# A change to a kernel

A Trainium2 kernel in Tile. Each change is traced through the code before it is run; then its result is given, and at the end why.

## The kernel

This version passes the check below. Parts that the changes do not touch are left out, as marked.

~~~python
from contextlib import ExitStack
import numpy as np
import concourse.bass as bass
import concourse.tile as tile
from concourse import mybir
from concourse._compat import with_exitstack
F32 = mybir.dt.float32
I32 = mybir.dt.int32
AF = mybir.ActivationFunctionType
ALU = mybir.AluOpType
AX = mybir.AxisListType
PSUM = bass.MemoryType.PSUM
DRAM = bass.MemoryType.DRAM
EngineType = mybir.EngineType
ORDERED = {EngineType.PE, EngineType.DVE, EngineType.Activation, EngineType.Pool, EngineType.SP}
P = 128
W = 256
HEADS = 4
DH = 32
NREL = 23
SCALE = DH ** -0.5
NEG = -1.0e30
NPAIR = 16
XC = 131
XW = 272
DEN_LOW, DEN_HIGH = 1.0e-24, 1.0e36
def host_constants():
# ... lines 28 to 41 left out
    hot = np.zeros((HEADS, 32, 64), np.float32)
# ... lines 43 to 53 left out
    for e in range(2):
        keep[:, 6 * e : 6 * e + 6, e, 0] = 1.0
        keep[:, 12:18, e, 0] = 1.0
        keep[:, 18 + e, e, 1] = 1.0
    sel = np.zeros((4, 32, P), np.float32)
    for ch in range(P):
        sel[:, ch % 8, ch] = 1.0
    return {
        "c_ident": ident,
        "c_sel": sel.reshape(P, P),
        "c_gavg": gavg,
        "c_kb": kb.reshape(P, 60),
        "c_flag": flag.reshape(2, 4 * NPAIR, 32),
        "c_hot": hot.reshape(P, 64),
        "c_keep": keep.reshape(P, 4),
    }
class Norms:
    def __init__(self, nc, glob, small, gavg, ns):
        self.nc, self.glob, self.small, self.gavg, self.ns = nc, glob, small, gavg, ns
    def new(self, name, tag):
        return self.glob.tile([P, self.ns * 4, 6], F32, tag=tag, name=name)
    def chunk(self, st, n, t):
        for c in range(t.shape[1] // 2):
            self.nc.vector.bn_stats(
                st[:, n + c, :], t[:, 2 * c : 2 * c + 2, :].rearrange("p a w -> p (a w)")
            )
    def group(self, st, ps_pool, name):
        nc, glob, small, gavg = self.nc, self.glob, self.small, self.gavg
        mv = small.tile([P, 2], F32, tag="mv", name=f"mv_{name}")
        nc.vector.bn_aggr(mv, st.rearrange("p n k -> p (n k)"))
        pm = ps_pool.tile([P, 512], F32, tag="pj", name=f"pm_{name}")
        nc.tensor.matmul(pm[:, 0:1], gavg, mv[:, 0:1], start=True, stop=True)
        mean = glob.tile([P, 1], F32, tag=f"mean_{name}", name=f"mean_{name}")
        nc.vector.tensor_copy(mean, pm[:, 0:1])
        d = small.tile([P, 1], F32, tag="d", name=f"d_{name}")
        nc.vector.tensor_sub(d, mv[:, 0:1], mean)
        q = small.tile([P, 1], F32, tag="q", name=f"q_{name}")
        nc.vector.tensor_mul(q, d, d)
        nc.vector.tensor_add(q, q, mv[:, 1:2])
        pv = ps_pool.tile([P, 512], F32, tag="pj", name=f"pv_{name}")
        nc.tensor.matmul(pv[:, 0:1], gavg, q, start=True, stop=True)
        v = small.tile([P, 1], F32, tag="v", name=f"v_{name}")
        nc.vector.tensor_scalar(v, pv[:, 0:1], 1e-5, None, ALU.add)
        sd = small.tile([P, 1], F32, tag="sd", name=f"sd_{name}")
        nc.scalar.activation(sd, v, AF.Sqrt)
        r0 = small.tile([P, 1], F32, tag="r0", name=f"r0_{name}")
# ... lines 100 to 103 left out
        rstd = glob.tile([P, 1], F32, tag=f"rstd_{name}", name=f"rstd_{name}")
        nc.vector.reciprocal(rstd, r0)
        return mean, rstd
def attention_fast(tc, io, x1_d, norm, st_x, st_y, tags, ends):
    nc = tc.nc
    x = io["x"]
    NB, _, H, _ = x.shape
    NS = H // 8
    NU = 2 * NB * NS
    with ExitStack() as l0:
        cst = l0.enter_context(tc.tile_pool(name="f_cst", bufs=1))
        ps_pj = l0.enter_context(tc.tile_pool(name="f_pj", bufs=4, space=PSUM))
        ps_s = l0.enter_context(tc.tile_pool(name="f_s", bufs=1, space=PSUM))
        def cload(name, src, shape):
            t = cst.tile(shape, F32, tag=f"f_{name}", name=f"f_{name}")
            nc.sync.dma_start(t, src)
            return t
        wqkvT = cload("wqkvT", io["w_qkvT"], [P, 3 * P])
        woT = cload("woT", io["w_outT"], [P, P])
        hot = cload("hot", io["c_hot"], [P, 64])
        keep = cload("keep", io["c_keep"], [P, 4])
        wq_s = cst.tile([P, P], F32, tag="f_wq_s", name="f_wq_s")
        nc.scalar.mul(wq_s, wqkvT[:, 0:P], SCALE)
        wkT = wqkvT[:, P : 2 * P]
        wvT = wqkvT[:, 2 * P : 3 * P]
        xn = [cst.tile([P, 2, 2, XC, 6], F32, tag=f"f_xn{i}", name=f"f_xn{i}") for i in range(2)]
        kt = [
            [cst.tile([P, 2, XC, 6], F32, tag=f"f_kt{r}{i}", name=f"f_kt{r}{i}") for i in range(2)]
            for r in range(2)
        ]
        vt = cst.tile([P, NPAIR, HEADS, 2, 33], F32, tag="f_vt", name="f_vt")
        sc = [ps_s.tile([P, 512], F32, tag=f"s{h}", name=f"f_s{h}") for h in range(HEADS)]
        xq = cst.tile([P, 4, 4, 4, 2 * NPAIR], F32, tag="f_xq", name="f_xq")
        wb = cst.tile([P, 4, 4, HEADS, 32], F32, tag="f_wb", name="f_wb")
        for i in range(2):
            nc.gpsimd.memset(xn[i], 0.0)
            for r in range(2):
                nc.gpsimd.memset(kt[r][i], 0.0)
        nc.gpsimd.memset(vt, 0.0)
        for c in range(2):
            nc.gpsimd.memset(vt[64 * c : 64 * c + 64, :, :, c, 32:33], 1.0)
        nc.gpsimd.memset(wb, 0.0)
        with ExitStack() as setup:
            sp = setup.enter_context(tc.tile_pool(name="f_setup", bufs=6))
            wq_nat = sp.tile([P, P], F32, tag="wq_nat", name="f_wq_nat", bufs=1)
            nc.sync.dma_start(wq_nat, io["w_q"])
            relT = sp.tile([P, 2 * NREL], F32, tag="relT", name="f_relT", bufs=1)
            nc.sync.dma_start(relT, io["relT"])
            g_rel = sp.tile([P, HEADS, 2 * NREL], F32, tag="g_rel", name="f_g_rel", bufs=1)
            for h in range(HEADS):
                pg = ps_pj.tile([P, 512], F32, tag="pj", name=f"f_pg_{h}")
# ... lines 155 to 168 left out
            for s in range(NS):
                t = sp.tile([P, 8, W], F32, tag="sx", name=f"f_sx_0_{s}")
                nc.sync.dma_start(t, x[0, :, 8 * s : 8 * s + 8, :])
                norm.chunk(st_x[0], 4 * s, t)
        rawp = l0.enter_context(tc.tile_pool(name="f_raw", bufs=4))
        x1p = l0.enter_context(tc.tile_pool(name="f_x1", bufs=2))
        wk = l0.enter_context(tc.tile_pool(name="f_wk", bufs=2))
        raws, norms, qs, cfs, pts, ots, rcs, ons, x1s = ({} for _ in range(9))
        def stats_chunk(b, c):
            t = rawp.tile([P, 4, W], F32, tag="sx", name=f"f_sx_{b}_{c}", bufs=2)
            nc.sync.dma_start(t, x[b, :, 4 * c : 4 * c + 4, :])
            norm.chunk(st_x[b], 2 * c, t)
        def load_rows(k):
            b, s = divmod(k, NS)
            t = rawp.tile([P, 10, W], F32, tag="raw", name=f"f_raw_{k}")
            n = min(10, H - 8 * s)
            nc.sync.dma_start(t[:, 0:n, :], x[b, :, 8 * s : 8 * s + n, :])
            raws[k] = t
        def normalise(k):
            b, s = divmod(k, NS)
            if s == 0:
                norms[b] = norm.group(st_x[b], ps_pj, f"x{b}")
                st_y[b] = norm.new(f"st_y{b}", tags[(2 * b + 2) % 3])
                if b + 1 < NB:
                    st_x[b + 1] = norm.new(f"st_x{b + 1}", tags[(2 * b + 1) % 3])
            mean, rstd = norms[b]
            cur, prev = xn[k % 2], xn[(k + 1) % 2]
            cells = cur.rearrange("p r c j i -> p (r c) j i")
            if s == 0:
                nc.gpsimd.memset(cells[:, :, :, 0:1], 0.0)
                lo = 0
            else:
                nc.gpsimd.tensor_copy(
                    cells[:, :, :, 0:2], prev.rearrange("p r c j i -> p (r c) j i")[:, :, :, 4:6]
                )
                lo = 1
            hi = min(10, H - 8 * s) // 2
            rows = raws[k].rearrange("p (i r) (j c) -> p c r j i", r=2, c=2)
            for c in range(2):
                nc.vector.tensor_scalar(
                    cur[:, :, c, 1:129, 1 + lo : 1 + hi], rows[:, c, :, :, lo:hi], mean, rstd,
                    ALU.subtract, ALU.mult,
                )
            if hi < 5:
                nc.gpsimd.memset(cells[:, :, :, 1 + hi : 6], 0.0)
        def by_place(k, columns):
            cells = xn[k % 2].rearrange("p r c j i -> p (r c) j i")[:, :, 1:129, 1:5]
            for t2 in columns:
                nc.gpsimd.tensor_copy(xq[:, t2], cells.rearrange("p a (m b) i -> p b i a m", b=4)[:, t2])
        def old_keys(u):
            k, r = divmod(u, 2)
            if k % NS > 0:
                nc.gpsimd.tensor_copy(kt[r][k % 2][:, :, :, 0:2], kt[r][(k + 1) % 2][:, :, :, 4:6])
        def keys(u):
            k, r = divmod(u, 2)
            s = k % NS
            cur, xt = kt[r][k % 2], xn[k % 2]
            def part(c, lo, hi):
                n = hi - lo
                pk = ps_pj.tile([P, 512], F32, tag="pj", name=f"f_pk_{u}_{c}_{lo}")
                nc.tensor.matmul(
                    pk[:, : n * P], wkT, xt[:, r, c, 1:129, lo:hi], start=True, stop=True
                )
                nc.scalar.copy(
                    cur[:, c, 1:129, lo:hi], pk[:, : n * P].rearrange("p (j i) -> p j i", i=n)
                )
            parts = [(c, 0, 2) for c in range(2)] if s == 0 else []
            return [lambda p=p: part(*p) for p in parts + [(c, 2, 6) for c in range(2)]]
        def queries(u):
            k, r = divmod(u, 2)
            q = wk.tile([P, 2, 512], F32, tag="q", name=f"f_q_{u}")
            qs[u] = q
            def part(c):
                pq = ps_pj.tile([P, 512], F32, tag="pj", name=f"f_pq_{u}_{c}")
                nc.tensor.matmul(
                    pq, wq_s, xn[k % 2][:, r, c, 1:129, 1:5], start=True, stop=True
                )
                nc.scalar.copy(q[:, c, :], pq)
            return [lambda c=c: part(c) for c in range(2)]
        def coefficients(k, t2):
            if t2 == 0:
                cfs[k] = wk.tile([P, 4, NPAIR, 2, 4, 4], F32, tag="cf", name=f"f_cf_{k}")
            cf = cfs[k].rearrange("p a n e b t -> p e b t (a n)")
            bank = []
            def part(t1):
                if t1 == 0:
                    bank.append(ps_pj.tile([P, 512], F32, tag="pj", name=f"f_pa_{k}_{t2}"))
                pa = bank[0]
                nc.tensor.matmul(
                    pa[:, P * t1 : P * t1 + P], wb[:, t2, t1].rearrange("p h x -> p (h x)"),
                    xq[:, t2, t1].rearrange("p a m -> p (a m)"), start=True, stop=True,
                )
                if t1 == 3:
                    by_e = pa.rearrange("p (t m e) -> p e t m", t=4, e=2)
                    nc.scalar.activation(
                        cf[:, 0, t2], by_e[:, 0], AF.Identity, bias=keep[:, 1:2], scale=keep[:, 0:1]
                    )
                    nc.vector.tensor_scalar(
                        cf[:, 1, t2], by_e[:, 1], keep[:, 2:3], keep[:, 3:4], ALU.mult, ALU.add
                    )
            return [lambda t=t: part(t) for t in range(4)]
        def values(u, j):
            k, r = divmod(u, 2)
            xt = xn[k % 2].rearrange("p r c j i -> p r c (j i)")
            bank = []
            def part(n):
                if n == 0:
                    bank.append(ps_pj.tile([P, 512], F32, tag="pj", name=f"f_pv_{u}_{j}"))
                pv = bank[0]
                for c in range(2):
                    o = 48 * (4 * j + n)
                    nc.tensor.matmul(
                        pv[64 * c : 64 * c + 64, P * n : P * n + P], xt[:, r, c, o : o + 64], wvT,
                        start=True, stop=True,
                    )
                if n == 3:
                    for c in range(2):
                        rows = slice(64 * c, 64 * c + 64)
                        (nc.vector.tensor_copy if c else nc.scalar.copy)(
                            vt[rows, 4 * j : 4 * j + 4, :, c, 0:32],
                            pv[rows].rearrange("p (n h d) -> p n h d", n=4, h=HEADS),
                        )
            return [lambda n=n: part(n) for n in range(4)]
        def biases(u):
            k, r = divmod(u, 2)
            for h in range(HEADS):
                rows = slice(32 * h, 32 * h + 32)
                for c in range(2):
                    nc.tensor.matmul(
                        sc[h][64 * c : 64 * c + 64, :], hot[rows, :],
                        cfs[k].rearrange("p a n e b t -> p a (n e b t)")[rows, 2 * r + c],
                        start=True, stop=False, skip_group_check=True,
                    )
        def scores(u, half):
            k, r = divmod(u, 2)
            keys_k = kt[r][k % 2].rearrange("p c j i -> p c (j i)")
            for n in range(8 * half, 8 * half + 8):
                for h in range(HEADS):
                    rows = slice(32 * h, 32 * h + 32)
                    for c in range(2):
                        nc.tensor.matmul(
                            sc[h][64 * c : 64 * c + 64, 32 * n : 32 * n + 32],
                            keys_k[rows, c, 48 * n : 48 * n + 64], qs[u][rows, c, 32 * n : 32 * n + 32],
                            start=False, stop=n == NPAIR - 1, skip_group_check=True,
                        )
            if half:
                pts[u] = wk.tile([P, HEADS, 512], F32, tag="p", name=f"f_p_{u}", bufs=1)
                for h in range(HEADS):
                    nc.scalar.activation(pts[u][:, h], sc[h], AF.Exp)
        def attend(u):
            p = pts.pop(u)
            ons[0] = on = wk.tile([P, 2, NPAIR, 32], F32, tag="on", name=f"f_on_{u}", bufs=1)
            k, r = divmod(u, 2)
            if r == 0:
                rcs[0] = wk.tile([P, 2, NPAIR, 2, 1], F32, tag="rc", name=f"f_rc_{k}")
            for lo, hi in ((0, 6), (6, 11), (11, NPAIR)):
                bank = ps_pj.tile([P, 512], F32, tag="pj", name=f"f_o_{u}_{lo}")
                po = bank[:, 0 : 66 * (hi - lo)].rearrange("p (n c d) -> p n c d", c=2, d=33)
                for n in range(lo, hi):
                    for h in range(HEADS):
                        nc.tensor.matmul(
                            po[32 * h : 32 * h + 32, n - lo], p[:, h, 32 * n : 32 * n + 32],
                            vt[:, n, h], start=True, stop=True,
                        )
                rc = rcs[0][:, r, lo:hi]
                nc.vector.reciprocal(rc, po[:, :, :, 32:33])
                nc.vector.tensor_tensor(
                    on[:, :, lo:hi].rearrange("p c n d -> p n c d"), po[:, :, :, 0:32],
                    rc.to_broadcast([P, hi - lo, 2, 32]), ALU.mult,
                )
        def turn(u):
            k, r = divmod(u, 2)
            on = ons[0]
            for c in range(2):
                ot = wk.tile([P, 512], F32, tag=f"ot{c}", name=f"f_ot_{u}_{c}", bufs=1)
                nc.vector.transpose(ot, on[:, c].rearrange("p n d -> p (n d)"))
                ots[u, c] = ot
            if r == 1:
                flat = rcs[0].rearrange("p a b c d -> p (a b c d)")
                ok = wk.tile([P, 4 * NPAIR], F32, tag="ok", name=f"f_ok_{k}")
                nc.vector.tensor_scalar(ok, flat, 1.0 / DEN_HIGH, None, ALU.is_ge)
                nc.vector.scalar_tensor_tensor(ok, flat, 1.0 / DEN_LOW, ok, ALU.is_le, ALU.mult)
                nc.vector.tensor_reduce(ends[:, k : k + 1], ok, AX.X, ALU.min)
        def project(u):
            k, r = divmod(u, 2)
            b, s = divmod(k, NS)
            x1s[u] = x1 = x1p.tile([P, 4, W], F32, tag="x1", name=f"f_x1_{u}")
            for c in range(2):
                py = ps_pj.tile([P, 512], F32, tag="pj", name=f"f_py_{u}_{c}")
                nc.tensor.matmul(py, woT, ots.pop((u, c)), start=True, stop=True)
                nc.vector.tensor_tensor(
                    x1[:, :, c:W:2], py.rearrange("p (m t) -> p t m", t=4), raws[k][:, r:8:2, c:W:2],
                    ALU.add,
                )
            nc.sync.dma_start(x1_d[b][s][:, r:8:2, :], x1)
            if r == 1:
                del raws[k]
        def result_stats(u):
            k, r = divmod(u, 2)
            norm.chunk(st_y[k // NS], 4 * (k % NS) + 2 * r, x1s.pop(u))
        def emit(parts):
            for f in parts:
                f()
        load_rows(0)
        load_rows(1)
        with tc.manual_schedule(engines=ORDERED):
            normalise(0)
            by_place(0, range(4))
            emit(keys(0) + queries(0))
            for t2 in range(4):
                emit(coefficients(0, t2))
            for u in range(NU + 1):
                k, r = divmod(u, 2)
                b, s = divmod(k, NS)
                if u == NU:
                    project(u - 1)
                    result_stats(u - 1)
                    break
                later, more = u + 1 < NU, k + 1 < NB * NS
                if r == 0:
                    if k + 2 < NB * NS:
                        load_rows(k + 2)
                    if more:
                        normalise(k + 1)
                if more:
                    by_place(k + 1, (2 * r, 2 * r + 1))
                if later:
                    old_keys(u + 1)
                biases(u)
                scores(u, 0)
                for j in range(4):
                    emit(values(u, j))
                scores(u, 1)
                if b + 1 < NB and s + 1 < NS:
                    stats_chunk(b + 1, 2 * s + r)
                    if u < 2:
                        stats_chunk(b + 1, 2 * NS - 2 + u)
                if later:
                    emit(keys(u + 1))
                if u > 0:
                    project(u - 1)
                attend(u)
                if more:
                    emit(coefficients(k + 1, 2 * r) + coefficients(k + 1, 2 * r + 1))
                turn(u)
                if u > 0:
                    result_stats(u - 1)
                if later:
                    emit(queries(u + 1))
                del qs[u]
def convolutions_fast(tc, io, x1_d, norm, st_y, out):
    nc = tc.nc
    NB, _, H, _ = io["x"].shape
    NS = H // 8
    with ExitStack() as l1:
        cst = l1.enter_context(tc.tile_pool(name="f_l1c", bufs=1))
        rawp = l1.enter_context(tc.tile_pool(name="f_raw1", bufs=4))
        tp = l1.enter_context(tc.tile_pool(name="f_t1", bufs=2))
        wk = l1.enter_context(tc.tile_pool(name="f_wk1", bufs=2))
        ps_pj = l1.enter_context(tc.tile_pool(name="f_ps_pj1", bufs=1, space=PSUM))
        ps_a = l1.enter_context(tc.tile_pool(name="f_ps_a", bufs=2, space=PSUM))
        ps_g = l1.enter_context(tc.tile_pool(name="f_ps_g", bufs=1, space=PSUM))
        ps_b = l1.enter_context(tc.tile_pool(name="f_ps_b", bufs=1, space=PSUM))
        w1 = cst.tile([P, 5, P], F32, tag="w1", name="w1")
        nc.sync.dma_start(w1, io["w1T"])
        w3 = cst.tile([P, 3], F32, tag="w3", name="w3")
        nc.sync.dma_start(w3, io["w3"])
        w4 = cst.tile([P, 3, 32], F32, tag="w4", name="w4")
        nc.sync.dma_start(w4, io["w4g"])
        sel = cst.tile([P, P], F32, tag="sel", name="sel")
        nc.sync.dma_start(sel, io["c_sel"])
        w1s = cst.tile([P, 2, P], F32, tag="w1s", name="w1s")
        nc.vector.tensor_add(w1s[:, 0], w1[:, 4], w1[:, 3])
        nc.vector.tensor_add(w1s[:, 1], w1[:, 2], w1[:, 1])
        xn = [cst.tile([P, 12, 260], F32, tag=f"xm{i}", name=f"xm{i}") for i in range(2)]
# ... lines 444 to 446 left out
        def load_rows1(b, s):
            if s == 0:
                pre = rawp.tile([P, 8, W], F32, tag="raw", name=f"raw1_{b}_pre")
                nc.sync.dma_start(pre[:, 5:8, :], x1_d[b][0][:, 0:3, :])
                raws[b, -1] = pre
            t = rawp.tile([P, 8, W], F32, tag="raw", name=f"raw1_{b}_{s}")
            nc.sync.dma_start(t[:, 0:5, :], x1_d[b][s][:, 3:8, :])
            if s + 1 < NS:
                nc.sync.dma_start(t[:, 5:8, :], x1_d[b][s + 1][:, 0:3, :])
            raws[b, s] = t
# ... lines 457 to 473 left out
        def start_strip(k):
            b, s = divmod(k, NS)
            if s == 0:
                norms[b] = norm.group(st_y[b], ps_pj, f"y{b}")
            load_rows1(b, s)
            normalise1(b, s, k, *norms[b])
        start_strip(0)
        for k in range(NB * NS):
            b, s = divmod(k, NS)
            xt = xn[k % 2]
            t1 = tp.tile([P, 10, W], F32, tag="t1", name=f"t1_{k}")
            if s == 0:
                nc.gpsimd.memset(t1[:, 0:1, :], 0.0)
                pa = ps_a.tile([P, 512], F32, tag="a", name=f"a_{k}_first")
# ... lines 488 to 498 left out
            sm = tp.tile([P, 6, W], F32, tag="sm", name=f"sm_{k}")
# ... lines 500 to 507 left out
            p0 = wk.tile([P, 4, W], F32, tag="p0", name=f"p0_{k}")
            p1 = tp.tile([P, 5, W], F32, tag="p1", name=f"p1_{k}")
            def taps(name, out, n, terms):
                pa = ps_a.tile([P, 512], F32, tag="a", name=f"a_{k}_{name}")
                for i, (w, rows) in enumerate(terms):
                    nc.tensor.matmul(
                        pa[:, : n * W], w, rows, start=i == 0, stop=i == len(terms) - 1
                    )
                if out is not None:
                    nc.scalar.copy(out.rearrange("p r w -> p (r w)"), pa[:, : n * W])
                return pa
            def rows(j, n=2):
                return xt[:, j : j + 2 * n - 1 : 2, 2 : 2 + W]
            if s == 0:
# ... lines 522 to 548 left out
            pg = ps_g.tile([P, 512], F32, tag="g", name=f"g_{k}")
# ... lines 550 to 556 left out
            t4 = wk.tile([P, 512], F32, tag="t4", name=f"t4_{k}")
            nc.scalar.copy(t4, pg)
            t3 = wk.tile([P, 8, W], F32, tag="t3", name=f"t3_{k}")
# ... lines 560 to 564 left out
            y = wk.tile([P, 8, W], F32, tag="y", name=f"y_{k}")
            for j in range(4):
                pb = ps_b.tile([P, 512], F32, tag=f"b{j}", name=f"b_{k}_{j}")
# ... lines 568 to 580 left out
def kernel_body(tc, io, out):
    nc = tc.nc
    NB, _, H, _ = io["x"].shape
    NS = H // 8
    with ExitStack() as ctx:
        glob = ctx.enter_context(tc.tile_pool(name="f_glob", bufs=1))
        dram = ctx.enter_context(tc.tile_pool(name="f_dram", bufs=1, space=DRAM))
        small = ctx.enter_context(tc.tile_pool(name="f_small", bufs=4))
        gavg = glob.tile([P, P], F32, tag="f_gavg", name="f_gavg")
        nc.sync.dma_start(gavg, io["c_gavg"])
        x1_d = [
            [dram.tile([P, 8, W], F32, tag=f"f_x1_{b}_{s}", name=f"f_x1_{b}_{s}") for s in range(NS)]
# ... lines 593 to 597 left out
        ends = glob.tile([P, NB * NS], F32, tag="f_ends", name="f_ends")
# ... lines 599 to 604 left out
def in_range(tc, glob, ends):
    nc = tc.nc
    with ExitStack() as ctx:
        sp = ctx.enter_context(tc.tile_pool(name="f_range", bufs=1))
        ps = ctx.enter_context(tc.tile_pool(name="f_range_ps", bufs=1, space=PSUM))
        both = sp.tile([P, 1], F32, tag="both", name="both")
        nc.vector.tensor_reduce(both, ends, AX.X, ALU.min)
        ones = sp.tile([P, 1], F32, tag="ones", name="ones")
        nc.vector.memset(ones, 1.0)
        total = ps.tile([P, 512], F32, tag="total", name="total")
        nc.tensor.matmul(total[0:1, 0:1], both, ones, start=True, stop=True)
        good = glob.tile([1, 1], I32, tag="good", name="good")
# ... lines 617 to 619 left out
def tile_halo_attention_then_conv(ctx: ExitStack, tc: tile.TileContext, io, out):
    nc = tc.nc
    x = io["x"]
    NB, _, H, _ = x.shape
    NS = H // 8
    glob = ctx.enter_context(tc.tile_pool(name="glob", bufs=1))
    dram = ctx.enter_context(tc.tile_pool(name="dram", bufs=1, space=DRAM))
    small = ctx.enter_context(tc.tile_pool(name="small", bufs=4))
    def load(name, src, shape):
        t = glob.tile(shape, F32, tag=name, name=name)
        nc.sync.dma_start(t, src)
        return t
    ident = load("ident", io["c_ident"], [P, P])
    gavg = load("gavg", io["c_gavg"], [P, P])
    x1_d = [
        [dram.tile([P, 8, W], F32, tag=f"x1_{b}_{s}", name=f"x1_{b}_{s}") for s in range(NS)]
        for b in range(NB)
    ]
    def new_stats(name, tag):
        return glob.tile([P, NS * 4, 6], F32, tag=tag, name=name)
    def chunk_stats(st, n, t):
        for c in range(t.shape[1] // 2):
            nc.vector.bn_stats(st[:, n + c, :], t[:, 2 * c : 2 * c + 2, :].rearrange("p a w -> p (a w)"))
    def group_norm(st, ps_pool, name):
        mv = small.tile([P, 2], F32, tag="mv", name=f"mv_{name}")
        nc.vector.bn_aggr(mv, st.rearrange("p n k -> p (n k)"))
        pm = ps_pool.tile([P, 512], F32, tag="pj", name=f"pm_{name}")
        nc.tensor.matmul(pm[:, 0:1], gavg, mv[:, 0:1], start=True, stop=True)
        mean = glob.tile([P, 1], F32, tag=f"mean_{name}", name=f"mean_{name}")
        nc.vector.tensor_copy(mean, pm[:, 0:1])
        d = small.tile([P, 1], F32, tag="d", name=f"d_{name}")
        nc.vector.tensor_sub(d, mv[:, 0:1], mean)
        q = small.tile([P, 1], F32, tag="q", name=f"q_{name}")
        nc.vector.tensor_mul(q, d, d)
        nc.vector.tensor_add(q, q, mv[:, 1:2])
        pv = ps_pool.tile([P, 512], F32, tag="pj", name=f"pv_{name}")
        nc.tensor.matmul(pv[:, 0:1], gavg, q, start=True, stop=True)
        v = small.tile([P, 1], F32, tag="v", name=f"v_{name}")
        nc.vector.tensor_scalar(v, pv[:, 0:1], 1e-5, None, ALU.add)
        sd = small.tile([P, 1], F32, tag="sd", name=f"sd_{name}")
        nc.scalar.activation(sd, v, AF.Sqrt)
        r0 = small.tile([P, 1], F32, tag="r0", name=f"r0_{name}")
# ... lines 662 to 665 left out
        rstd = glob.tile([P, 1], F32, tag=f"rstd_{name}", name=f"rstd_{name}")
# ... lines 667 to 669 left out
    with ExitStack() as l0:
        cst = l0.enter_context(tc.tile_pool(name="l0c", bufs=1))
        ps_pj = l0.enter_context(tc.tile_pool(name="ps_pj", bufs=3, space=PSUM))
        ps_s = l0.enter_context(tc.tile_pool(name="ps_s", bufs=2, space=PSUM))
        ps_t = l0.enter_context(tc.tile_pool(name="ps_t", bufs=1, space=PSUM))
        ps_o = l0.enter_context(tc.tile_pool(name="ps_o", bufs=1, space=PSUM))
        def cload(name, src, shape):
            t = cst.tile(shape, F32, tag=name, name=name)
            nc.sync.dma_start(t, src)
            return t
# ... lines 680 to 682 left out
        wq_s = cst.tile([P, P], F32, tag="wq_s", name="wq_s")
# ... lines 684 to 686 left out
        wb = cst.tile([P, 4, 8, HEADS, 32], F32, tag="wb", name="wb")
        xn = [cst.tile([P, 12, XW], F32, tag=f"xn{i}", name=f"xn{i}") for i in range(2)]
        kt = [cst.tile([P, 4, 6, 130], F32, tag=f"kt{i}", name=f"kt{i}") for i in range(2)]
        qbd = [cst.tile([P, NPAIR, HEADS, 4, 8], F32, tag=f"qbd{i}", name=f"qbd{i}") for i in range(2)]
        abd = cst.tile([P, 4, NPAIR, HEADS, 4, 8], F32, tag="abd", name="abd")
        xu = [cst.tile([P, NPAIR, 6, 10], F32, tag=f"xu{i}", name=f"xu{i}") for i in range(2)]
        pt = [cst.tile([P, 8, 64], F32, tag=f"pt{i}", name=f"pt{i}") for i in range(3)]
        vt = [cst.tile([P, 4, HEADS, 33], F32, tag=f"vt{i}", name=f"vt{i}") for i in range(3)]
# ... lines 695 to 707 left out
        sp = setup.enter_context(tc.tile_pool(name="setup", bufs=1))
        wq_nat = sp.tile([P, P], F32, tag="wq_nat", name="wq_nat")
        nc.sync.dma_start(wq_nat, io["w_q"])
        relT = sp.tile([P, 2 * NREL], F32, tag="relT", name="relT")
        nc.sync.dma_start(relT, io["relT"])
        g_rel = sp.tile([P, HEADS, 2 * NREL], F32, tag="g_rel", name="g_rel")
        for h in range(HEADS):
            pg = ps_pj.tile([P, 512], F32, tag="pj", name=f"pg_{h}")
# ... lines 716 to 730 left out
        for s in range(NS):
            t = sp.tile([P, 8, W], F32, tag="sx", name=f"sx_0_{s}", bufs=6)
# ... lines 733 to 735 left out
        rawp = l0.enter_context(tc.tile_pool(name="raw", bufs=3))
        x1p = l0.enter_context(tc.tile_pool(name="x1", bufs=3))
        wk = l0.enter_context(tc.tile_pool(name="wk", bufs=2))
        def stats_chunk(b, c):
            t = rawp.tile([P, 4, W], F32, tag="sx", name=f"sx_{b}_{c}", bufs=2)
            nc.sync.dma_start(t, x[b, :, 4 * c : 4 * c + 4, :])
            chunk_stats(st_x[b], 2 * c, t)
        raws = {}
        def load_rows(b, s):
            if s == 0:
                pre = rawp.tile([P, 2, W], F32, tag="pre", name=f"raw_{b}_pre", bufs=1)
                nc.sync.dma_start(pre, x[b, :, 0:2, :])
                raws[b, -1] = pre
            t = rawp.tile([P, 8, W], F32, tag="raw", name=f"raw_{b}_{s}")
            n = min(8, H - 8 * s - 2)
            nc.sync.dma_start(t[:, 0:n, :], x[b, :, 8 * s + 2 : 8 * s + 2 + n, :])
            raws[b, s] = t
        def normalise(b, s, k, mean, rstd):
            cur, prev = xn[k % 2], xn[(k + 1) % 2]
            if s == 0:
                nc.gpsimd.memset(cur[:, 0:2, :], 0.0)
                nc.vector.tensor_scalar(
                    cur[:, 2:4, 2 : 2 + W], raws[b, -1], mean, rstd, ALU.subtract, ALU.mult
                )
            else:
                nc.gpsimd.tensor_copy(cur[:, 0:4, 0:260], prev[:, 8:12, 0:260])
            n = min(8, H - 8 * s - 2)
            nc.vector.tensor_scalar(
                cur[:, 4 : 4 + n, 2 : 2 + W], raws[b, s][:, 0:n, :], mean, rstd, ALU.subtract, ALU.mult
            )
            if n < 8:
                nc.gpsimd.memset(cur[:, 4 + n : 12, :], 0.0)
        def keys(b, s, k):
            cur, prev = kt[k % 2], kt[(k + 1) % 2]
            xt = xn[k % 2]
            if s > 0:
                nc.gpsimd.tensor_copy(cur[:, :, 0:2, :], prev[:, :, 4:6, :])
            for ab in range(4):
                r, c = ab // 2, ab % 2
                for lo, hi in ((0, 2), (2, 6)) if s == 0 else ((2, 6),):
                    n = hi - lo
                    pk = ps_pj.tile([P, 512], F32, tag="pj", name=f"pk_{k}_{ab}_{lo}")
                    nc.tensor.matmul(
                        pk[:, : n * P], wkT, xt[:, 2 * lo + r : 2 * hi : 2, 2 + c : 2 + W : 2],
                        start=True, stop=True,
                    )
                    nc.scalar.copy(
                        cur[:, ab, lo:hi, 1:129], pk[:, : n * P].rearrange("p (r c) -> p r c", c=P)
                    )
        def unfold(k, ab):
            r, c = ab // 2, ab % 2
            xv = xn[k % 2].rearrange("p r (k c) -> p k r c", c=16)
            nc.gpsimd.tensor_copy(xu[ab % 2][:, :, :, 0:8], xv[:, 0:NPAIR, r : r + 11 : 2, c : c + 15 : 2])
            nc.gpsimd.tensor_copy(xu[ab % 2][:, :, :, 8:10], xv[:, 1 : NPAIR + 1, r : r + 11 : 2, c : c + 3 : 2])
        def biases(k):
            xv = xn[k % 2].rearrange("p r (k c) -> p r c k", c=16)
            for t1 in range(4):
                pa = ps_pj.tile([P, 512], F32, tag="pj", name=f"pa_{k}_{t1}")
                for v in range(8):
                    col = 2 + 8 * (v // 4) + 2 * (v % 4)
                    c, k0 = col % 16, col // 16
                    nc.tensor.matmul(
                        pa[:, 64 * v : 64 * v + 64],
                        wb[:, t1, v].rearrange("p h r -> p (h r)"),
                        xv[:, 2 + 2 * t1 : 4 + 2 * t1, c : c + 2, k0 : k0 + NPAIR],
                        start=True, stop=True,
                    )
                for h in range(HEADS):
                    nc.scalar.copy(
                        abd[32 * h : 32 * h + 16, :, :, h, t1, :].rearrange("p k n v -> p (k n) v"),
                        pa[32 * h : 32 * h + 16, :].rearrange("p (v m) -> p m v", v=8),
                    )
        def queries(k, ab):
            r, c = ab // 2, ab % 2
            pq = ps_pj.tile([P, 512], F32, tag="pj", name=f"pq_{k}_{ab}")
            nc.tensor.matmul(
                pq, wq_s, xn[k % 2][:, 2 + r : 10 : 2, 2 + c : 2 + W : 2], start=True, stop=True
            )
            for h in range(HEADS):
                nc.scalar.copy(
                    qbd[ab % 2][32 * h : 32 * h + 32, :, h].rearrange("p n t v -> p t n v"),
                    pq[32 * h : 32 * h + 32, :].rearrange("p (t n v) -> p t n v", t=4, v=8),
                )
        def values(i):
            k, g = divmod(i, 8)
            ab, half = divmod(g, 2)
            pv = ps_pj.tile([P, 512], F32, tag="pj", name=f"pv_{i}")
            for j in range(8):
                r0 = 64 * (j % 2)
                nc.tensor.matmul(
                    pv[r0 : r0 + 60, P * (j // 2) : P * (j // 2) + P],
                    xu[ab % 2][:, 8 * half + j].rearrange("p r c -> p (r c)"), wvT, start=True, stop=True,
                )
            for r0 in (0, 64):
                (nc.vector.tensor_copy if r0 else nc.scalar.copy)(
                    vt[i % 3][r0 : r0 + 60, :, :, 0:32],
                    pv[r0 : r0 + 60, :].rearrange("p (j h d) -> p j h d", j=4, h=HEADS),
                )
        def scores(i):
            k, g = divmod(i, 8)
            ab, half = divmod(g, 2)
            ps = ps_s.tile([P, 8, 64], F32, tag="s", name=f"s_{i}")
            for j in range(8):
                c0 = 8 * (8 * half + j)
                dst = ps[:, j, 0:60]
                nc.tensor.matmul(
                    dst, qbd[ab % 2][:, 8 * half + j].rearrange("p h t v -> p (h t v)"),
                    kt[k % 2][:, ab, :, c0 : c0 + 10], start=True, stop=False,
                )
                nc.tensor.matmul(
                    dst, abd[:, ab, 8 * half + j].rearrange("p h t v -> p (h t v)"), kb,
                    start=False, stop=True,
                )
            mx = wk.tile([P, 8, 1], F32, tag="mx", name=f"mx_{i}")
            nc.vector.tensor_reduce(mx, ps[:, :, 0:60], AX.X, ALU.max)
            p = pt[i % 3]
            nc.vector.tensor_tensor(p[:, :, 0:60], ps[:, :, 0:60], mx.to_broadcast([P, 8, 60]), ALU.subtract)
            nc.scalar.activation(p[:, :, 0:60], p[:, :, 0:60], AF.Exp)
        pts = {}
        def transposes(i):
            p = pt[i % 3]
            pp = ps_t.tile([P, 4, P], F32, tag="t", name=f"t_{i}")
            for j in range(4):
                nc.tensor.transpose(pp[:, j, :], p[:, 2 * j : 2 * j + 2, :].rearrange("p a b -> p (a b)"), ident)
            t = wk.tile([P, 4, P], F32, tag="ptT", name=f"ptT_{i}")
            if i % 2:
                nc.scalar.copy(t, pp)
            else:
                nc.vector.tensor_copy(t, pp)
            pts[i] = t
        po = {}
        def attend(i):
            half = i % 2
            if half == 0:
                for par in range(2):
                    po[par] = ps_o.tile([P, 8, 33], F32, tag=f"o{par}", name=f"o_{i}_{par}")
            t = pts.pop(i)
            v = vt[i % 3]
            for j in range(4):
                for par in range(2):
                    r0 = 64 * par
                    for h in range(HEADS):
                        nc.tensor.matmul(
                            po[par][32 * h : 32 * h + 32, 4 * half + j, :],
                            t[r0 : r0 + 60, j, 32 * h : 32 * h + 32],
                            v[r0 : r0 + 60, j, h, :],
                            start=True, stop=True,
                        )
        ots = {}
        def head_outputs(i):
            on = wk.tile([P, 8, 2, 32], F32, tag="on", name=f"on_{i}", bufs=1)
            for par in range(2):
                rc = wk.tile([P, 8, 1], F32, tag="rc", name=f"rc_{i}_{par}")
                nc.vector.reciprocal(rc, po[par][:, :, 32:33])
                nc.vector.tensor_tensor(
                    on[:, :, par, :], po[par][:, :, 0:32], rc.to_broadcast([P, 8, 32]), ALU.mult
                )
            ot = wk.tile([P, 512], F32, tag="ot", name=f"ot_{i}")
            nc.vector.transpose(ot, on.rearrange("p a b d -> p (a b d)"))
            ots[i] = ot
        x1s = {}
        def project(i, b, s):
            k, g = divmod(i, 8)
            ab = g // 2
            r, c = ab // 2, ab % 2
            if c == 0:
                x1s[0] = x1p.tile([P, 4, W], F32, tag="x1", name=f"x1_{k}_{r}")
            x1 = x1s[0]
            ot = ots.pop(i)
            py = ps_pj.tile([P, 512], F32, tag="pj", name=f"py_{i}")
            nc.tensor.matmul(
                py, woT, ot.rearrange("p (n t q) -> p t n q", n=NPAIR, t=4), start=True, stop=True
            )
            pr = py.rearrange("p (t c) -> p t c", t=4)
            above = raws[b, s - 1] if s == 0 else raws[b, s - 1][:, 6:8, :]
            nc.vector.tensor_tensor(x1[:, 0, c:W:2], pr[:, 0, :], above[:, r, c:W:2], ALU.add)
            nc.vector.tensor_tensor(
                x1[:, 1:4, c:W:2], pr[:, 1:4, :], raws[b, s][:, r:6:2, c:W:2], ALU.add
            )
            if c == 1:
                nc.gpsimd.dma_start(x1_d[b][s][:, r:8:2, :], x1)
                chunk_stats(st_y[b], 4 * s + 2 * r, x1)
            if ab == 3:
                del raws[b, s - 1]
        norms = {}
        def prepare(k):
            b, s = divmod(k, NS)
            if s == 0:
                norms[b] = group_norm(st_x[b], ps_pj, f"x{b}")
                st_y[b] = new_stats(f"st_y{b}", f"st{(2 * b + 2) % 3}")
                if b + 1 < NB:
                    st_x[b + 1] = new_stats(f"st_x{b + 1}", f"st{(2 * b + 1) % 3}")
            normalise(b, s, k, *norms[b])
            keys(b, s, k)
# ... lines 930 to 960 left out
    with ExitStack() as l1:
        cst = l1.enter_context(tc.tile_pool(name="l1c", bufs=1))
        rawp = l1.enter_context(tc.tile_pool(name="raw1", bufs=4))
        tp = l1.enter_context(tc.tile_pool(name="t1", bufs=2))
        wk = l1.enter_context(tc.tile_pool(name="wk1", bufs=2))
        ps_pj = l1.enter_context(tc.tile_pool(name="ps_pj1", bufs=1, space=PSUM))
        ps_a = l1.enter_context(tc.tile_pool(name="ps_a", bufs=3, space=PSUM))
        ps_b = l1.enter_context(tc.tile_pool(name="ps_b", bufs=3, space=PSUM))
        w1 = cst.tile([P, 5, P], F32, tag="w1", name="w1")
        nc.sync.dma_start(w1, io["w1T"])
        w3 = cst.tile([P, 3], F32, tag="w3", name="w3")
        nc.sync.dma_start(w3, io["w3"])
        w4 = cst.tile([P, 3, P], F32, tag="w4", name="w4")
        nc.sync.dma_start(w4, io["w4"])
        xn = [cst.tile([P, 12, 260], F32, tag=f"xm{i}", name=f"xm{i}") for i in range(2)]
# ... lines 976 to 978 left out
        def load_rows1(b, s):
            if s == 0:
                pre = rawp.tile([P, 8, W], F32, tag="raw", name=f"raw1_{b}_pre")
                nc.sync.dma_start(pre[:, 5:8, :], x1_d[b][0][:, 0:3, :])
                raws[b, -1] = pre
            t = rawp.tile([P, 8, W], F32, tag="raw", name=f"raw1_{b}_{s}")
            nc.sync.dma_start(t[:, 0:5, :], x1_d[b][s][:, 3:8, :])
            if s + 1 < NS:
                nc.sync.dma_start(t[:, 5:8, :], x1_d[b][s + 1][:, 0:3, :])
            raws[b, s] = t
# ... lines 989 to 1005 left out
        def start_strip(k):
            b, s = divmod(k, NS)
            if s == 0:
                norms[b] = group_norm(st_y[b], ps_pj, f"y{b}")
            load_rows1(b, s)
            normalise1(b, s, k, *norms[b])
        start_strip(0)
        for k in range(NB * NS):
            b, s = divmod(k, NS)
            xt = xn[k % 2]
            t1 = tp.tile([P, 10, W], F32, tag="t1", name=f"t1_{k}")
            if s == 0:
                nc.gpsimd.memset(t1[:, 0:1, :], 0.0)
                pa = ps_a.tile([P, 512], F32, tag="a", name=f"a_{k}_first")
# ... lines 1020 to 1030 left out
            for j in (2, 4, 6, 8):
                n = 1 if j == 8 and s + 1 == NS else 2
                pa = ps_a.tile([P, 512], F32, tag="a", name=f"a_{k}_{j}")
# ... lines 1034 to 1039 left out
            t3 = wk.tile([P, 8, W], F32, tag="t3", name=f"t3_{k}")
# ... lines 1041 to 1045 left out
            y = wk.tile([P, 8, W], F32, tag="y", name=f"y_{k}")
            for j in range(0, 8, 2):
                pb = ps_b.tile([P, 512], F32, tag="b", name=f"b_{k}_{j}")
# ... lines 1049 to 1063 left out
def lay_out(inputs):
# ... lines 1065 to 1070 left out
    return {
# ... lines 1072 to 1075 left out
        "relT": c(np.tile(rel, (HEADS, 1))),
        "w1T": c(np.asarray(inputs["L1_conv_w1"])[:, :, :, 0].transpose(1, 2, 0)),
        "w3": c(np.asarray(inputs["L1_conv_w3"])[:, 0, :, 0]),
        "w4": c(np.tile(w4, (1, 1, P // w4.shape[-1]))),
# ... lines 1080 to 1082 left out
def kernel(**inputs):
# ... lines 1084 to 1087 left out
    io = {
        n: nc.dram_tensor(f"in_{n}", a.shape, mybir.dt.from_np(a.dtype), kind="ExternalInput").ap()
        for n, a in arrays.items()
    }
    out = nc.dram_tensor("out", arrays["x"].shape, F32, kind="ExternalOutput").ap()
# ... lines 1093 to 1097 left out
~~~

## The check

Each version is built for the chip and then run in the instruction-level simulator with its race detector on. The run must end, and the outputs must be finite and agree with the reference within bounds. A version can fail by a data race, a semaphore race, a deadlock, NaN or inf, wrong values, a read of memory that it has not written, or a refusal by the build. The simulator fills memory that was never written with NaN and refuses most reads of bytes that still belong to an earlier tile. Tile gives a tile its slot at its first write; tiles of one tag take their slots in the order in which the code first writes them, while other ready work may be reordered; a deadlock over slots is found when the kernel is built.

## Change 1, to the kernel above

~~~diff
--- before.py
+++ after.py
@@ -66,6 +66,7 @@
         "c_flag": flag.reshape(2, 4 * NPAIR, 32),
         "c_hot": hot.reshape(P, 64),
         "c_keep": keep.reshape(P, 4),
+        "c_head": np.stack([(np.arange(P) // DH % 2 == i) for i in range(2)], 1).astype(np.float32),
     }
 class Norms:
     def __init__(self, nc, glob, small, gavg, ns):
@@ -122,6 +123,7 @@
         woT = cload("woT", io["w_outT"], [P, P])
         hot = cload("hot", io["c_hot"], [P, 64])
         keep = cload("keep", io["c_keep"], [P, 4])
+        head = cload("head", io["c_head"], [P, 2])
         wq_s = cst.tile([P, P], F32, tag="f_wq_s", name="f_wq_s")
         nc.scalar.mul(wq_s, wqkvT[:, 0:P], SCALE)
         wkT = wqkvT[:, P : 2 * P]
@@ -132,7 +134,10 @@
             for r in range(2)
         ]
         vt = cst.tile([P, NPAIR, HEADS, 2, 33], F32, tag="f_vt", name="f_vt")
-        sc = [ps_s.tile([P, 512], F32, tag=f"s{h}", name=f"f_s{h}") for h in range(HEADS)]
+        sc = [
+            [ps_s.tile([P, 8, 2, 32], F32, tag=f"s{g}{i}", name=f"f_s{g}{i}") for i in range(2)]
+            for g in range(2)
+        ]
         xq = cst.tile([P, 4, 4, 4, 2 * NPAIR], F32, tag="f_xq", name="f_xq")
         wb = cst.tile([P, 4, 4, HEADS, 32], F32, tag="f_wb", name="f_wb")
         for i in range(2):
@@ -236,14 +241,18 @@
             return [lambda p=p: part(*p) for p in parts + [(c, 2, 6) for c in range(2)]]
         def queries(u):
             k, r = divmod(u, 2)
-            q = wk.tile([P, 2, 512], F32, tag="q", name=f"f_q_{u}")
+            q = wk.tile([P, 2, NPAIR, 2, 32], F32, tag="q", name=f"f_q_{u}")
             qs[u] = q
             def part(c):
                 pq = ps_pj.tile([P, 512], F32, tag="pj", name=f"f_pq_{u}_{c}")
                 nc.tensor.matmul(
                     pq, wq_s, xn[k % 2][:, r, c, 1:129, 1:5], start=True, stop=True
                 )
-                nc.scalar.copy(q[:, c, :], pq)
+                for i in range(2):
+                    nc.scalar.activation(
+                        q[:, c, :, i], pq.rearrange("p (n x) -> p n x", n=NPAIR), AF.Copy,
+                        scale=head[:, i : i + 1],
+                    )
             return [lambda c=c: part(c) for c in range(2)]
         def coefficients(k, t2):
             if t2 == 0:
@@ -270,51 +279,53 @@
         def values(u, j):
             k, r = divmod(u, 2)
             xt = xn[k % 2].rearrange("p r c j i -> p r c (j i)")
-            bank = []
-            def part(n):
-                if n == 0:
-                    bank.append(ps_pj.tile([P, 512], F32, tag="pj", name=f"f_pv_{u}_{j}"))
-                pv = bank[0]
+            pv = ps_pj.tile([P, 512], F32, tag="pj", name=f"f_pv_{u}_{j}")
+            for n in range(4):
+                o = 48 * (4 * j + n)
                 for c in range(2):
-                    o = 48 * (4 * j + n)
                     nc.tensor.matmul(
                         pv[64 * c : 64 * c + 64, P * n : P * n + P], xt[:, r, c, o : o + 64], wvT,
                         start=True, stop=True,
                     )
-                if n == 3:
-                    for c in range(2):
-                        rows = slice(64 * c, 64 * c + 64)
-                        (nc.vector.tensor_copy if c else nc.scalar.copy)(
-                            vt[rows, 4 * j : 4 * j + 4, :, c, 0:32],
-                            pv[rows].rearrange("p (n h d) -> p n h d", n=4, h=HEADS),
-                        )
-            return [lambda n=n: part(n) for n in range(4)]
+            for c in range(2):
+                rows = slice(64 * c, 64 * c + 64)
+                (nc.vector.tensor_copy if c else nc.scalar.copy)(
+                    vt[rows, 4 * j : 4 * j + 4, :, c, 0:32],
+                    pv[rows].rearrange("p (n h d) -> p n h d", n=4, h=HEADS),
+                )
         def biases(u):
             k, r = divmod(u, 2)
-            for h in range(HEADS):
-                rows = slice(32 * h, 32 * h + 32)
-                for c in range(2):
-                    nc.tensor.matmul(
-                        sc[h][64 * c : 64 * c + 64, :], hot[rows, :],
-                        cfs[k].rearrange("p a n e b t -> p a (n e b t)")[rows, 2 * r + c],
-                        start=True, stop=False, skip_group_check=True,
-                    )
-        def scores(u, half):
-            k, r = divmod(u, 2)
-            keys_k = kt[r][k % 2].rearrange("p c j i -> p c (j i)")
-            for n in range(8 * half, 8 * half + 8):
-                for h in range(HEADS):
+            for i, half in ((1, 1), (0, 0), (0, 1), (1, 0)):
+                for h in (i, i + 2):
                     rows = slice(32 * h, 32 * h + 32)
                     for c in range(2):
                         nc.tensor.matmul(
-                            sc[h][64 * c : 64 * c + 64, 32 * n : 32 * n + 32],
-                            keys_k[rows, c, 48 * n : 48 * n + 64], qs[u][rows, c, 32 * n : 32 * n + 32],
-                            start=False, stop=n == NPAIR - 1, skip_group_check=True,
+                            sc[h // 2][half][64 * c : 64 * c + 64, :, i], hot[rows, :],
+                            cfs[k][rows, 2 * r + c, 8 * half : 8 * half + 8].rearrange(
+                                "p n e b t -> p n (e b t)"
+                            ),
+                            start=True, stop=False, skip_group_check=True,
                         )
-            if half:
-                pts[u] = wk.tile([P, HEADS, 512], F32, tag="p", name=f"f_p_{u}", bufs=1)
-                for h in range(HEADS):
-                    nc.scalar.activation(pts[u][:, h], sc[h], AF.Exp)
+        def scores(u):
+            k, r = divmod(u, 2)
+            keys_k = kt[r][k % 2].rearrange("p c j i -> p c (j i)")
+            for n in range(NPAIR):
+                for g in range(2):
+                    rows = slice(64 * g, 64 * g + 64)
+                    for c in range(2):
+                        nc.tensor.matmul(
+                            sc[g][n // 8][64 * c : 64 * c + 64, n % 8].rearrange("p i x -> p (i x)"),
+                            keys_k[rows, c, 48 * n : 48 * n + 64],
+                            qs[u][rows, c, n].rearrange("p i x -> p (i x)"),
+                            start=False, stop=n % 8 == 7, skip_group_check=True,
+                        )
+            pts[u] = wk.tile([P, 2, NPAIR, 2, 32], F32, tag="p", name=f"f_p_{u}", bufs=1)
+            for half in range(2):
+                for g in range(2):
+                    nc.scalar.activation(
+                        pts[u][:, g, 8 * half : 8 * half + 8].rearrange("p n i x -> p (n i x)"),
+                        sc[g][half].rearrange("p n i x -> p (n i x)"), AF.Exp,
+                    )
         def attend(u):
             p = pts.pop(u)
             ons[0] = on = wk.tile([P, 2, NPAIR, 32], F32, tag="on", name=f"f_on_{u}", bufs=1)
@@ -327,7 +338,7 @@
                 for n in range(lo, hi):
                     for h in range(HEADS):
                         nc.tensor.matmul(
-                            po[32 * h : 32 * h + 32, n - lo], p[:, h, 32 * n : 32 * n + 32],
+                            po[32 * h : 32 * h + 32, n - lo], p[:, h // 2, n, h % 2],
                             vt[:, n, h], start=True, stop=True,
                         )
                 rc = rcs[0][:, r, lo:hi]
@@ -377,45 +388,37 @@
             emit(keys(0) + queries(0))
             for t2 in range(4):
                 emit(coefficients(0, t2))
-            for u in range(NU + 1):
+            for u in range(NU):
                 k, r = divmod(u, 2)
                 b, s = divmod(k, NS)
-                if u == NU:
-                    project(u - 1)
-                    result_stats(u - 1)
-                    break
                 later, more = u + 1 < NU, k + 1 < NB * NS
                 if r == 0:
                     if k + 2 < NB * NS:
                         load_rows(k + 2)
                     if more:
                         normalise(k + 1)
+                elif b + 1 < NB:
+                    stats_chunk(b + 1, 2 * s)
+                    stats_chunk(b + 1, 2 * s + 1)
                 if more:
                     by_place(k + 1, (2 * r, 2 * r + 1))
                 if later:
                     old_keys(u + 1)
                 biases(u)
-                scores(u, 0)
+                scores(u)
                 for j in range(4):
-                    emit(values(u, j))
-                scores(u, 1)
-                if b + 1 < NB and s + 1 < NS:
-                    stats_chunk(b + 1, 2 * s + r)
-                    if u < 2:
-                        stats_chunk(b + 1, 2 * NS - 2 + u)
-                if later:
-                    emit(keys(u + 1))
-                if u > 0:
-                    project(u - 1)
-                attend(u)
+                    values(u, j)
                 if more:
                     emit(coefficients(k + 1, 2 * r) + coefficients(k + 1, 2 * r + 1))
+                attend(u)
                 turn(u)
+                if later:
+                    emit(queries(u + 1) + keys(u + 1))
                 if u > 0:
                     result_stats(u - 1)
-                if later:
-                    emit(queries(u + 1))
+                project(u)
                 del qs[u]
+            result_stats(NU - 1)
 def convolutions_fast(tc, io, x1_d, norm, st_y, out):
     nc = tc.nc
     NB, _, H, _ = io["x"].shape
~~~

### Trace

1. The diff in order.
- `host_constants` gains `"c_head"`, [128, 2], and `cload("head", ...)` reads it.
- `sc` changes from four [P, 512] tiles, one per head, to `sc[g][half]` of [P, 8, 2, 32], tags `s00` to `s11`.
- `queries`: `q` becomes [P, 2, 16, 2, 32], written by two scaled copies.
- `values` runs at once instead of returning parts.
- `biases` uses the order (1,1), (0,0), (0,1), (1,0) for (i, half), each with `start=True`.
- `scores` runs once per u with K=64. `pts` and the `attend` operand are re-indexed.
- The main loop drops the trip u == NU, moves `project`, `queries` and `keys`, and changes when `stats_chunk` runs.

2. `c_head`: `np.arange(P) // DH % 2 == i` is 1 on heads 0 and 2 for i=0, and on heads 1 and 3 for i=1. Stacking on axis 1 gives [128, 2] float32. `kernel` builds `io` from `arrays`; the lines adding the constants there are left out. The DMA writes `head` before `scale=head[:, i : i + 1]`, a legal [P,1] pointer scale on ScalarE. This closes on the `cload` line.

3. Space. In PSUM, a `sc` tile is 8·2·32·4 = 2048 bytes, one bank; four of them and the four `pj` slots make eight banks, as before. In SBUF, `q` grows from 4096 to 8192 bytes in two slots, so +8192, plus one small constant. The printed `cst` tiles come to about 86.4 KB, raw and sx 49152, x1 8192, and wk with the new `q` 50176, together near 194 KB. H is not printed, so the `f_glob` total cannot be formed. No overrun is shown.

4. Shapes. `sc[g][half][64c:64c+64, :, i]` is [64, 8, 32], and `cfs[k][rows, 2r+c, 8half:8half+8]` rearranged is [32, 8, 32]. In `scores`, stationary [64, 64] and moving [64, 64] write [64, 64]. Zeroed heads in `q` make the K=64 product separate by i: the i=0 half holds only head 2g and the i=1 half only head 2g+1. `p[:, h // 2, n, h % 2]` takes the matching slice. The indices agree.

5. Do the bias sums survive until `scores`? Follow `sc[0][1]` at u=0. The pair (1,1) writes i=1 columns for h=1 with `start=True`. Later (0,1) writes i=0 columns for h=0 in the same bank and partitions, again with `start=True`. The Trainium skill's PSUM page states that such a matmul clears the written-bits of the whole 2 KiB bank on the quadrants written, not only of its own columns. The i=1 data remains, but its bits are now clear. `scores` follows with `start=False` over all 64 columns of a pair: i=0 adds, i=1 overwrites. Heads 1 and 3 lose the bias in half 1. In `sc[0][0]`, (0,0) precedes (1,0), so heads 0 and 2 lose it in half 0. The earlier code had one `start=True` per bank and partition half. This gives wrong scores, finite by themselves. `skip_group_check=True` is set on these calls.

6. Row tiles. In `sc[0][1]`, h=1 (rows 32–63) and then h=0 (rows 0–31) write one bank. The PSUM page warns that writes from different row tiles into one bank must not run together. Between them stand matmuls on h=3, h=0 and h=2, and the h=0 matmuls for `sc[0][0]` occupy the later writer's row group first. MATMULs start and finish in program order, but no wait is printed between the two. A possible collision remains, not a certain one.

7. `values` removes closures only; the matmuls and the copies to `vt` keep their order. `vt` of u is written before `attend(u)`, and Tile orders the rewrite against the previous reads. `project(u)` reads `ots[u, c]` made by `turn(u)` just above and `raws[k]`, deleted only at r == 1. `result_stats(u - 1)` pops the tile from the preceding trip; at most two x1 tiles are live against `bufs=2`. The last is popped by `result_stats(NU - 1)`. `keys(u + 1)` and `queries(u + 1)` read `xn` of k or k+1, normalised earlier. These places close.

8. The moved statistics. The old code ran `stats_chunk(b + 1, 2 * s + r)` for s < NS−1, and at u = 0 and 1 also chunks 2NS−2 and 2NS−1. All 2NS chunks were therefore issued before the last strip. The new code runs chunks 2s and 2s+1 at r == 1 of every strip, the last included. Who reads `st_x[b + 1]`, and when?

9. Trips for b=0. At u=1: chunks 0 and 1, `st_x[1][:, 0:4]`. In a middle trip u=2s+1: `st_x[1][:, 4s : 4s+4]`. At u=2NS−2, s=NS−1 and r=0: `normalise(k + 1)` is called with k+1=NS, so s == 0 there and `norm.group(st_x[1], ...)` runs `bn_aggr(mv, st.rearrange("p n k -> p (n k)"))` over all 4·NS entries. Only entries 0 to 4NS−5 have been written. Entries 4NS−4 to 4NS−1 come from chunks 2NS−2 and 2NS−1 at u=2NS−1, one trip later. The schedule is manual on all listed engines, and nothing could order a read after a later write in any case.

10. What are those bytes? `st_x[1]` is made with `tags[1]`; within the printed trips, b=0's `st_y[0]` takes `tags[2]`, and `st_x[0]` is filled at set-up. No printed line writes the `tags[1]` slot earlier. The last four entries are thus never-written bytes, which the simulator fills with NaN. `bn_aggr` reads them for `mv`, on which `mean_x1`, `rstd_x1` and `normalise(NS)` depend. This needs NB of at least 2, which the `b + 1 < NB` branches and per-batch `norms` point to.

11. Can the range test hide it? `ends` takes `ok` from comparisons, so a NaN denominator might select the other path; the deciding lines of `in_range` and its caller are left out. The unwritten read comes earlier in the run. `st_y[1]` shares `tags[1]`, yet its first write comes at `result_stats(2NS)`, after the late chunk writes, so no slot deadlock follows.

12. Ranking. The early `bn_aggr` is certain on every schedule; by its cause it is a read of unwritten statistics. The lost biases in step 5 are also certain, but surface only in the comparison. The row-tile collision is only possible. The forecast is failure through NaN, with the unwritten read itself as the next likeliest report and wrong values after that.

Verdict before the run: it produces NaN or inf (chance of passing: 3 in 100).

### Result

The version failed with a data race.

~~~text
PsumBankConflict: PSUM bank conflict (core 0): PE WRITE(f_s01_160) and the earlier PE WRITE(f_s01_160) both use PSUM bank 5, partitions 0-31, and nothing orders them: the earlier instruction is PE instruction #29 and engine PE is only synchronized with PE instructions through #28. PSUM collision: two Tensor Engine matmuls from different row tiles (stationary operands at SBUF partitions 32 and 0, tiling mode 32x64) write the same PSUM bank quadrant (partitions 0-63 and 0-63) without ordering. The PE array runs different row tiles of one tiling mode concurrently; on trn2 this is NRT error 1004 (PSUM_COLLISION) at 4 or more fp32 columns per matmul and silently wrong sums at 1-2 columns.
Prior Instruction I-529 :  PE Matmult wait:S[DVE_49]>=145 out=[dt.float32@f_s01_160_set+32:[[512, 64], [64, 8], [1, 32]]] in=[dt.float32@f_cf_0_493_set+65792:[[2048, 32], [1, 256]], dt.float32@f_hot_144_set+2048:[[64, 32], [1, 64]]] start_tensor_calc=True stop_tensor_calc=False tile_size=(32, 64) tile_position=(32, 0) 
Current Instruction I-537 :  PE Matmult out=[dt.float32@f_s01_160_set:[[512, 64], [64, 8], [1, 32]]] in=[dt.float32@f_cf_0_493_set+256:[[2048, 32], [1, 256]], dt.float32@f_hot_144_set:[[64, 32], [1, 64]]] start_tensor_calc=True stop_tensor_calc=False tile_size=(32, 64) tile_position=(0, 0) 
~~~

## Trying a fix

Step 6 found it: in `f_s01`, PE #29 (I-529, h=1, rows 32) and I-537 (h=0, row 0) write bank 5 from different row tiles. Masked 64-row stationaries give each bank one row tile. Steps 5 and 9 name two further faults, mended here too: repeated starts, late statistics.

~~~diff
--- before.py
+++ after.py
@@ -125,4 +125,7 @@
         keep = cload("keep", io["c_keep"], [P, 4])
         head = cload("head", io["c_head"], [P, 2])
+        hot_i = cst.tile([P, 2, 64], F32, tag="f_hot_i", name="f_hot_i")
+        for i in range(2):
+            nc.vector.tensor_scalar(hot_i[:, i], hot, head[:, i : i + 1], None, ALU.mult)
         wq_s = cst.tile([P, P], F32, tag="f_wq_s", name="f_wq_s")
         nc.scalar.mul(wq_s, wqkvT[:, 0:P], SCALE)
@@ -296,14 +299,14 @@
         def biases(u):
             k, r = divmod(u, 2)
-            for i, half in ((1, 1), (0, 0), (0, 1), (1, 0)):
-                for h in (i, i + 2):
-                    rows = slice(32 * h, 32 * h + 32)
+            for i, half in ((0, 0), (0, 1), (1, 0), (1, 1)):
+                for g in range(2):
+                    rows = slice(64 * g, 64 * g + 64)
                     for c in range(2):
                         nc.tensor.matmul(
-                            sc[h // 2][half][64 * c : 64 * c + 64, :, i], hot[rows, :],
+                            sc[g][half][64 * c : 64 * c + 64, :, i], hot_i[rows, i],
                             cfs[k][rows, 2 * r + c, 8 * half : 8 * half + 8].rearrange(
                                 "p n e b t -> p n (e b t)"
                             ),
-                            start=True, stop=False, skip_group_check=True,
+                            start=i == 0, stop=False, skip_group_check=True,
                         )
         def scores(u):
@@ -398,7 +401,10 @@
                     if more:
                         normalise(k + 1)
-                elif b + 1 < NB:
+                elif b + 1 < NB and s + 1 < NS:
                     stats_chunk(b + 1, 2 * s)
                     stats_chunk(b + 1, 2 * s + 1)
+                    if s == 0:
+                        stats_chunk(b + 1, 2 * NS - 2)
+                        stats_chunk(b + 1, 2 * NS - 1)
                 if more:
                     by_place(k + 1, (2 * r, 2 * r + 1))
~~~

Both bias writes and the scores of `sc[g][half]` now start at row 64g. Only i=0 clears the written-bits, so i=1 overwrites its own columns and `scores` adds to both. All 2·NS statistics chunks precede `normalise(NS)`. `hot_i` adds 512 bytes per partition. The four chunks at u=1 pass two `sx` slots in queue order, without a cycle. A pass is likely; the unprinted lines and SBUF total leave a small risk. Chance of passing: 87 in 100.

The patched version passed the check.

The run confirms that the three hunks together pass; none was tested alone, and the patched version was not run on a chip. The patch cures the collision: both bias writers of a bank start at row 64g. It keeps `q`, the four `sc` tiles and the K=64 scores, and gives up the 32-row bias products, half of each stationary now being zeros, and the mixed order of the pairs. No other printed place needs mending.

## Why change 1 failed

The rule, stated by the message and by the Trainium skill's PSUM page, is that different row tiles of one tiling mode may not write the same 32-partition quadrant of one PSUM bank unordered. Program order on TensorE does not supply that order. In the passing kernel each `sc[h]` was written only from rows 32h, so each bank had one row tile.

On a chip the hazard is real: the PSUM page reports error 1004 at four or more columns, and here there are 8·32 = 256. Whether this pair, with seven matmuls between, overlaps in time is not run.

The trace in hindsight. Step 6 named this pair, then called it "A possible collision remains, not a certain one". It assumed that program order and a row group in use between them weaken the hazard. The PSUM page says software must synchronise different row tiles, and the printed loop holds only bias matmuls of one mode between the writers. Step 12 ranked it last, though `biases(0)` comes in the first trip, while the read of unwritten statistics in steps 8 to 10 needs u=2NS−2. By first occurrence the row-tile collision stood ahead of that read, so the verdict named the wrong failure.

Step 5 is sound by the page: the second `start=True` clears the bits. The patched version lacks that fault through `start=i == 0`. Steps 8 and 9 also agree with the printed code for NB of at least 2, a value that is not printed; the patched version lacks that fault, since it issues chunks 2·NS−2 and 2·NS−1 under `if s == 0`. The message reports neither, so no run shows either as a failure.

To carry over. When K<128 matmuls into one PSUM bank are regrouped, list the stationary start partition of every writer per bank and 32-partition quadrant; in one such quadrant two row tiles of one tiling mode with nothing ordering them are a fault at the first such pair, whatever matmuls of the same mode lie between.
